# VectorE step order in the pipelined cross-attention kernel: the residual split of x relative to the score and softmax work

A Trainium2 kernel in raw Bass, reviewed for correctness before it was run.

## The reference

~~~python
import numpy as np
import jax
import jax.numpy as jnp
def _softmax(x, axis=-1):
    return jax.nn.softmax(x, axis=axis)
def _gelu(x):
    return jax.nn.gelu(x, approximate=True)
def _silu(x):
    return jax.nn.silu(x)
def _sigmoid(x):
    return jax.nn.sigmoid(x)
def _layernorm(x, axis=-1, eps=1e-05):
    m = jnp.mean(x, axis=axis, keepdims=True)
    v = jnp.var(x, axis=axis, keepdims=True)
    return (x - m) / jnp.sqrt(v + eps)
def _scatter_add(tgt, idx, src, axis=0):
    return tgt.at[idx].add(src)
def _segment_sum(src, seg, n):
    return jax.ops.segment_sum(src, seg, n)
kernel_name = 'mk_xattn_seq_d1_seqx_r2_015b94'
def setup_inputs(seed: int=0):
    np.random.seed(seed)
    _w = jnp.asarray
    def _rec_inputs():
        import jax
        import jax.numpy as jnp
        _rk = jax.random.key(seed)
        x = -0.0001108 + 0.9999 * jax.random.normal(jax.random.fold_in(_rk, 1), (2, 2048, 640), jnp.float32)
        _lenS = 2048 - jax.random.randint(jax.random.fold_in(_rk, 7), (2,), 0, max(1, 2048 // 4) + 1, jnp.int32)
        _lenS2 = 77 - jax.random.randint(jax.random.fold_in(_rk, 8), (2,), 0, max(1, 77 // 4) + 1, jnp.int32)
        _ctx_2048P = jax.random.normal(jax.random.fold_in(_rk, 11), (2, 16, 1024), jnp.float32)
        _ctx_2048c = jax.random.dirichlet(jax.random.fold_in(_rk, 511), 0.3 * jnp.ones((16,), jnp.float32), (2, 77))
        _ctx_2048t = jnp.einsum('bsk,bkd->bsd', _ctx_2048c, _ctx_2048P)
        _ctx_2048t = _ctx_2048t * jax.lax.rsqrt(jnp.mean(jnp.square(_ctx_2048t)) + 1e-12) * 0.953939
        ctx_2048 = -0.000395056 + 1.00006 * (_ctx_2048t + 0.3 * jax.random.normal(jax.random.fold_in(_rk, 611), (2, 77, 1024), jnp.float32))
        return (x, ctx_2048)
    x, ctx_2048 = _rec_inputs()
    def _L0_xattn_setup():
        import jax, jax.numpy as jnp
        import numpy as np
        NUM_HEADS = 20
        TEXT_LEN = 77
        IP_SCALE = 1.0
        def _attend(q, k, v, sm_scale):
            scores = jnp.einsum('bhsd,bhld->bhsl', q, k) * sm_scale
            probs = jax.nn.softmax(scores, axis=-1)
            return jnp.einsum('bhsl,bhld->bhsd', probs, v)
        def _split_heads(x, h):
            b, s, c = x.shape
            return x.reshape(b, s, h, c // h).transpose(0, 2, 1, 3)
        def _merge_heads(x):
            b, h, s, d = x.shape
            return x.transpose(0, 2, 1, 3).reshape(b, s, h * d)
        key = jax.random.key(seed)
        ks = jax.random.split(key, 8)
        B, S, C, CC, L = (8, 2048, 640, 1024, TEXT_LEN + 4)
        sd_q = 1.0 / np.sqrt(C)
        sd_kv = 1.0 / np.sqrt(CC)
        return {'hidden_states': jax.random.normal(ks[0], (B, S, C), jnp.float32), 'encoder_hidden_states': jax.random.normal(ks[1], (B, L, CC), jnp.float32), 'Wq': jax.random.normal(ks[2], (C, C), jnp.float32) * sd_q, 'Wk': jax.random.normal(ks[3], (C, CC), jnp.float32) * sd_kv, 'Wv': jax.random.normal(ks[4], (C, CC), jnp.float32) * sd_kv, 'Wk_ip': jax.random.normal(ks[5], (C, CC), jnp.float32) * sd_kv, 'Wv_ip': jax.random.normal(ks[6], (C, CC), jnp.float32) * sd_kv, 'Wo': jax.random.normal(ks[7], (C, C), jnp.float32) * sd_q, 'bo': jnp.zeros((C,), jnp.float32)}
    _L0_xattn_all = _L0_xattn_setup()
    _L0_xattn_in = {k: v for k, v in _L0_xattn_all.items() if k in ('Wq', 'Wk', 'Wv', 'Wk_ip', 'Wv_ip', 'Wo', 'bo')}
    del _L0_xattn_all
    return {'x': x, 'ctx_2048': ctx_2048, 'L0_xattn_Wq': _L0_xattn_in['Wq'], 'L0_xattn_Wk': _L0_xattn_in['Wk'], 'L0_xattn_Wv': _L0_xattn_in['Wv'], 'L0_xattn_Wk_ip': _L0_xattn_in['Wk_ip'], 'L0_xattn_Wv_ip': _L0_xattn_in['Wv_ip'], 'L0_xattn_Wo': _L0_xattn_in['Wo'], 'L0_xattn_bo': _L0_xattn_in['bo']}
def reference(x, ctx_2048, L0_xattn_Wq, L0_xattn_Wk, L0_xattn_Wv, L0_xattn_Wk_ip, L0_xattn_Wv_ip, L0_xattn_Wo, L0_xattn_bo):
    import jax
    import jax.numpy as jnp
    def _L0_xattn_ref(hidden_states, encoder_hidden_states, Wq, Wk, Wv, Wk_ip, Wv_ip, Wo, bo):
        import jax, jax.numpy as jnp
        import numpy as np
        NUM_HEADS = 20
        TEXT_LEN = 77
        IP_SCALE = 1.0
        def _attend(q, k, v, sm_scale):
            scores = jnp.einsum('bhsd,bhld->bhsl', q, k) * sm_scale
            probs = jax.nn.softmax(scores, axis=-1)
            return jnp.einsum('bhsl,bhld->bhsd', probs, v)
        def _split_heads(x, h):
            b, s, c = x.shape
            return x.reshape(b, s, h, c // h).transpose(0, 2, 1, 3)
        def _merge_heads(x):
            b, h, s, d = x.shape
            return x.transpose(0, 2, 1, 3).reshape(b, s, h * d)
        residual = hidden_states
        B, S, C = hidden_states.shape
        H = NUM_HEADS
        D = C // H
        sm_scale = 1.0 / jnp.sqrt(jnp.asarray(D, hidden_states.dtype))
        text = encoder_hidden_states[:, :TEXT_LEN, :]
        ip = encoder_hidden_states[:, TEXT_LEN:, :]
        q = _split_heads(hidden_states @ Wq.T, H)
        k = _split_heads(text @ Wk.T, H)
        v = _split_heads(text @ Wv.T, H)
        out_text = _merge_heads(_attend(q, k, v, sm_scale))
        k_ip = _split_heads(ip @ Wk_ip.T, H)
        v_ip = _split_heads(ip @ Wv_ip.T, H)
        out_ip = _merge_heads(_attend(q, k_ip, v_ip, sm_scale))
        out = out_text + IP_SCALE * out_ip
        out = out @ Wo.T + bo
        return out + residual
    x = _L0_xattn_ref(x, ctx_2048, L0_xattn_Wq, L0_xattn_Wk, L0_xattn_Wv, L0_xattn_Wk_ip, L0_xattn_Wv_ip, L0_xattn_Wo, L0_xattn_bo)
    return x
_drawn_inputs = setup_inputs
def setup_inputs(seed=0):
    import zlib
    import numpy as np
    out = dict(_drawn_inputs(seed))
    spreads = {'L0_xattn_bo': (0.0, 0.1)}
    factors = {}
    for name, (base, spread) in spreads.items():
        noise = np.random.default_rng([zlib.crc32(name.encode()), seed]).standard_normal(out[name].shape)
        drawn = base * np.exp(spread * noise) if base else spread * noise
        out[name] = jnp.asarray(drawn.astype(out[name].dtype))
    for name, factor in factors.items():
        out[name] = (out[name] * factor).astype(out[name].dtype)
    return out
~~~

## The kernel before

This version deadlocked:

~~~text
DeadlockException: Deadlock detected!
simulate(): machine quiescent with 10 timeline(s) still parked — deadlock:
  core 0 I-1425: parked on SemWait { wait: SyncWait { sync_type: semaphore, id: 141, ant_name: Some("plo_dve"), wait_mode: sem_ge_imm, wait_value: Some(4), wait_reg: None }, receive_overhead_ns: 8 }
  core 0 I-1427: parked on DeviceAcquire { device: Engine { engine: Activation, component: WAIT_STAGE }, role: OTHER, parts: DeviceParts { mask: 65535, mode: 0 } }
  core 0 I-1429: parked on DeviceAcquire { device: Engine { engine: Activation, component: WAIT_STAGE }, role: OTHER, parts: DeviceParts { mask: 65535, mode: 0 } }
  core 0 I-142: parked on SemWait { wait: SyncWait { sync_type: semaphore, id: 137, ant_name: Some("mT_copied"), wait_mode: sem_ge_imm, wait_value: Some(5), wait_reg: None }, receive_overhead_ns: 0 }
  core 0 I-3031: parked on SemWait { wait: SyncWait { sync_type: semaphore, id: 125, ant_name: Some("xhi_done"), wait_mode: sem_ge_imm, wait_value: Some(9), wait_reg: None }, receive_overhead_ns: 7 }
  core 0 I-3033: parked on DeviceAcquire { device: Engine { engine: DVE, component: WAIT_STAGE }, role: OTHER, parts: DeviceParts { mask: 65535, mode: 0 } }
  core 0 I-4537: parked on DeviceAcquire { device: Engine { engine: PE, component: WAIT_STAGE }, role: OTHER, parts: DeviceParts { mask: 65535, mode: 0 } }
[cut]
~~~

~~~python
import numpy as np
from contextlib import ExitStack
import concourse.bass as bass
from concourse import mybir
F32 = mybir.dt.float32
F32R = mybir.dt.float32r
F16 = mybir.dt.float16
ALU = mybir.AluOpType
ACT = mybir.ActivationFunctionType
AX_X = mybir.AxisListType.X
HEADS = 20
P = 128
TB = 512
MM32 = 3
def xattn_kernel(nc, x, ctx, wq, wk, wv, wo, bo, out):
    NB, _, G, _ = x.shape
    C = G * P
    HG = HEADS // G
    D = C // HEADS
    CC = ctx.shape[1]
    BL = ctx.shape[2]
    B = 2
    L = BL // B
    BPB = NB // B
    NU = NB * G
    TT = TB // P
    SCALE = float(D) ** -0.5
    TINY = 1e-30
    RS = 3
    KR = 3 * D + 1
    def split(u):
        return u // G, u % G
    def slot_uses(u):
        t, g = split(u)
        per_block = len([h for h in range(G) if h % RS == g % RS])
        return per_block * t + g // RS + 1
    def slot_before(u):
        g = u % G
        return next(v for v in range(u - 1, u - 2 * G, -1) if v % G % RS == g % RS)
    def out_tile(s):
        t, g = split(s)
        t, k = (t - 1, g - 1) if g >= 1 else (t - 2, G - 1)
        return (t, k) if 0 <= t < NB else None
    def x_split_at(s):
        t, g = split(s)
        return t + 1 if g == 3 and 0 <= t < NB - 1 else None
    def attn_split_at(s):
        t, g = split(s)
        return t - 1 if g == 0 and 1 <= t <= NB else None
    STEPS = range(-2, NU + G + 2)
    DVE_CHUNKS, POOL_CHUNKS = (1, 3), (0, 2, 4)
    DVE_HEADS, POOL_HEADS = (0,), (1, 2, 3)
    with ExitStack() as stack:
        def sb(name, shape, dt, into=stack):
            return into.enter_context(nc.sbuf_tensor(name, shape, dt))
        def sem(name):
            return stack.enter_context(nc.semaphore(name))
        wq_hi = sb("wq_hi", [P, G, C], F32R)
        wq_lo = sb("wq_lo", [P, G, C], F32R)
        wo_hi = sb("wo_hi", [P, G, C], F32R)
        wo_lo = sb("wo_lo", [P, G, C], F32R)
        k_packed = sb("k_packed", [P, G, HG, BL], F32R)
        k_diag = sb("k_diag", [P, G, B, HG * L], F32R)
        v_hi = sb("v_hi", [L, B, C], F16)
        v_lo = sb("v_lo", [L, B, C], F16)
        v_scale = sb("v_scale", [P, G], F32)
        v_inv = sb("v_inv", [P, G], F32)
        bias = sb("bias", [P, G], F32)
        ident = sb("ident", [P, P], F32)
        ones = sb("ones", [L, D], F16)
        x_f = sb("x_f", [P, G, TB], F32)
        x_hi = sb("x_hi", [P, G, TB], F32R)
        x_lo = sb("x_lo", [P, G, TB], F32R)
        q_hi = sb("q_hi", [P, RS, TB], F32R)
        q_lo = sb("q_lo", [P, RS, TB], F32R)
        q_packed = sb("q_packed", [P, RS, HG, TB], F32R)
        mx = sb("mx", [P, RS, HG, TT], F32)
        mxT = sb("mxT", [HG * TT, RS, P], F32R)
        early = ExitStack()
        stage_a = sb("stage_a", [P, CC, C], F32, early)
        stage_b = sb("stage_b", [P, CC, C], F32, early)
        ctx_sb = sb("ctx_sb", [P, CC, BL], F32, early)
        vT = sb("vT", [P, G, BL], F32, early)
        k_hi = sb("k_hi", [P, G, BL], F32R, early)
        k_lo = sb("k_lo", [P, G, BL], F32R, early)
        early.close()
        p_f = sb("p_f", [L, 2, TB], F32)
        p_hi = sb("p_hi", [L, HG, TB], F16)
        p_lo = sb("p_lo", [L, HG, TB], F16)
        rden = sb("rden", [P, TB], F32)
        attn = sb("attn", [P, G, TB], F32)
        attn_hi = sb("attn_hi", [P, G, TB], F32R)
        attn_lo = sb("attn_lo", [P, G, TB], F32R)
        x_res = sb("x_res", [P, RS, TB], F32)
        out_sb = sb("out_sb", [P, RS, TB], F32)
        def bank(name):
            return stack.enter_context(nc.psum_tensor(name, [P, 512], F32))
        ps_q, ps_o, ps_pv, ps_den = bank("ps_q"), bank("ps_o"), bank("ps_pv"), bank("ps_den")
        ps_s = [bank("ps_s0"), bank("ps_s1")]
        ps_m = [bank("ps_m0"), bank("ps_m1")]
        ps_v = [ps_s[0], ps_s[1], ps_pv, ps_den]
        ps_mT = ps_m[0][0:HG * TT, 512 - P:512]
        wq_in, wk_in, wv_in, wo_in, ctx_in, bias_in = (sem(n) for n in (
            "wq_in", "wk_in", "wv_in", "wo_in", "ctx_in", "bias_in"))
        wq_hi_done, wq_lo_done, wo_hi_done, wo_lo_done = (sem(n) for n in (
            "wq_hi_done", "wq_lo_done", "wo_hi_done", "wo_lo_done"))
        zero_done, const_done, diag_done, kpack_in = (sem(n) for n in ("zero_done", "const_done", "diag_done", "kpack_in"))
        kproj_done, khi_done, klo_done = (sem(n) for n in ("kproj_done", "khi_done", "klo_done"))
        vproj_done, vmax_done, vinv_done, vT_done, vtr_done, vhi_done, vlo_done = (sem(n) for n in (
            "vproj_done", "vmax_done", "vinv_done", "vT_done", "vtr_done", "vhi_done", "vlo_done"))
        x_in, xhi_done, xlo_dve, xlo_pool = sem("x_in"), sem("xhi_done"), sem("xlo_dve"), sem("xlo_pool")
        q_done, qhi_done, qlo_done = sem("q_done"), sem("qhi_done"), sem("qlo_done")
        pack_in = [sem(f"pack_in{i}") for i in range(RS)]
        PACK = 16 * (2 * HG + 1)
        ms_done, max_done, mT_done, mT_copied = sem("ms_done"), sem("max_done"), sem("mT_done"), sem("mT_copied")
        s_done, pf_done, phi_done = sem("s_done"), sem("pf_done"), sem("phi_done")
        plo_dve, plo_pool = sem("plo_dve"), sem("plo_pool")
        packhi_done = sem("packhi_done")
        pv_done, rden_done, norm_done = sem("pv_done"), sem("rden_done"), sem("norm_done")
        ahi_done, alo_dve, alo_pool = sem("ahi_done"), sem("alo_dve"), sem("alo_pool")
        o_done, outs_done = sem("o_done"), sem("outs_done")
        res_in = [sem(f"res_in{i}") for i in range(RS)]
        out_in = [sem(f"out_in{i}") for i in range(RS)]
        block = stack.enter_context(nc.Block())
        @block.sync
        def _(sp):
            sp.dma_start(stage_a[:, 0:G, :], wq).then_inc(wq_in, 16)
            sp.dma_start(x_f[:, :, :], x[0]).then_inc(x_in, 16)
            sp.dma_start(ctx_sb[:, :, :], ctx).then_inc(ctx_in, 16)
            sp.dma_start(stage_b[:, :, :], wk).then_inc(wk_in, 16)
            sp.dma_start(bias[:, :], bo).then_inc(bias_in, 16)
            sp.wait_ge(wq_hi_done, G)
            sp.wait_ge(wq_lo_done, G)
            sp.dma_start(stage_a[:, :, :], wv).then_inc(wv_in, 16)
            sp.wait_ge(kproj_done, G)
            sp.dma_start(stage_b[:, 0:G, :], wo).then_inc(wo_in, 16)
            sp.wait_ge(khi_done, G)
            sp.wait_ge(klo_done, G)
            for i in range(HG):
                for row, src in ((0, k_hi), (D, k_hi), (2 * D, k_lo)):
                    sp.dma_start(k_packed[row:row + D, :, i, :].bitcast(F32),
                                 src[D * i:D * (i + 1), :, :].bitcast(F32)).then_inc(kpack_in, 16)
            def load_x(t):
                sp.wait_ge(xhi_done, G * t)
                sp.wait_ge(xlo_dve, len(DVE_CHUNKS) * t)
                sp.wait_ge(xlo_pool, len(POOL_CHUNKS) * t)
                sp.dma_start(x_f[:, :, :], x[t]).then_inc(x_in, 16)
            def load_max(u):
                t, g = split(u)
                sp.wait_ge(mT_copied, u + 1)
                if slot_before(u) >= 0:
                    sp.wait_ge(s_done, HG * (slot_before(u) + 1))
                sp.dma_start(q_packed[3 * D:KR, g % RS, :, :].bitcast(F32).rearrange("o i (a c) -> o (i a) c", c=P),
                             mxT[:, g % RS, :].bitcast(F32)).then_inc(pack_in[g % RS], 16)
            def pack_q(u):
                t, g = split(u)
                if slot_before(u) >= 0:
                    sp.wait_ge(s_done, HG * (slot_before(u) + 1))
                sp.wait_ge(qhi_done, u + 1)
                for row, src, done in ((2 * D, q_hi, None), (D, q_lo, qlo_done)):
                    if done is not None:
                        sp.wait_ge(done, u + 1)
                    for i in range(HG):
                        sp.dma_start(q_packed[row:row + D, g % RS, i, :].bitcast(F32),
                                     src[D * i:D * (i + 1), g % RS, :].bitcast(F32)).then_inc(pack_in[g % RS], 16)
            for s in STEPS:
                if 0 <= s + 1 < NU:
                    load_max(s + 1)
                if 0 <= s + 2 < NU:
                    pack_q(s + 2)
                if s % G == 3 and 0 <= s // G + 2 < NB:
                    load_x(s // G + 2)
        @block.gpsimd
        def _(pool):
            nc.gpsimd.memset(k_diag[:, :, :, :].bitcast(F32), 0.0).then_inc(const_done, 1)
            pool.wait_ge(const_done, 1)
            nc.gpsimd.memset(k_packed[3 * D:KR, :, :, :].bitcast(F32), -1.0).then_inc(const_done, 1)
            pool.wait_ge(const_done, 2)
            nc.gpsimd.memset(ones[:, :], 1.0).then_inc(const_done, 1)
            pool.wait_ge(const_done, 3)
            nc.gpsimd.memset(ident[:, :], 0.0).then_inc(zero_done, 1)
            pool.wait_ge(zero_done, 1)
            nc.gpsimd.affine_select(out=ident[:, :], in_=ident[:, :], compare_op=ALU.not_equal, fill=1.0,
                                    base=0, pattern=[[-1, P]], channel_multiplier=1).then_inc(const_done, 1)
            def x_low(t, chunks):
                for c in chunks:
                    pool.wait_ge(xhi_done, G * t + c + 1)
                    nc.gpsimd.tensor_tensor(x_lo[:, c, :], x_f[:, c, :], x_hi[:, c, :].bitcast(F32),
                                            ALU.subtract).then_inc(xlo_pool, 1)
            def p_low(u, i):
                pool.wait_ge(phi_done, HG * u + i + 1)
                pool.wait_ge(pf_done, HG * u + i + 1)
                if u >= 1:
                    pool.wait_ge(pv_done, u)
                nc.gpsimd.tensor_tensor(p_lo[:, i, :], p_f[:, i % 2, :], p_hi[:, i, :],
                                        ALU.subtract).then_inc(plo_pool, 1)
            x_low(0, POOL_CHUNKS)
            pool.wait_ge(wo_in, 16)
            for c in range(G):
                pool.wait_ge(wo_hi_done, c + 1)
                nc.gpsimd.tensor_tensor(wo_lo[:, c, :], stage_b[:, c, :], wo_hi[:, c, :].bitcast(F32),
                                        ALU.subtract).then_inc(wo_lo_done, 1)
            for s in STEPS:
                xt, at = x_split_at(s), attn_split_at(s)
                if xt is not None:
                    x_low(xt, POOL_CHUNKS[:2])
                if 0 <= s < NU:
                    p_low(s, 1)
                    p_low(s, 2)
                if xt is not None:
                    x_low(xt, POOL_CHUNKS[2:])
                if 0 <= s < NU:
                    p_low(s, 3)
                if at is not None:
                    for c in POOL_CHUNKS:
                        pool.wait_ge(ahi_done, G * at + c + 1)
                        nc.gpsimd.tensor_tensor(attn_lo[:, c, :], attn[:, c, :], attn_hi[:, c, :].bitcast(F32),
                                                ALU.subtract).then_inc(alo_pool, 1)
        @block.scalar
        def _(act):
            def x_high(t, chunks):
                act.wait_ge(x_in, 16 * (t + 1))
                if t >= 1:
                    act.wait_ge(q_done, G * t)
                for c in chunks:
                    nc.scalar.copy(x_hi[:, c, :], x_f[:, c, :]).then_inc(xhi_done, 1)
            act.wait_ge(wq_in, 16)
            for c in range(G):
                nc.scalar.copy(wq_hi[:, c, :], stage_a[:, c, :]).then_inc(wq_hi_done, 1)
            x_high(0, range(G))
            def q_high(u):
                t, g = split(u)
                act.wait_ge(q_done, u + 1)
                if slot_before(u) >= 0:
                    act.wait_ge(s_done, HG * (slot_before(u) + 1))
                nc.scalar.copy(q_hi[:, g % RS, :], ps_q[:, :]).then_inc(qhi_done, 1)
                act.wait_ge(qhi_done, u + 1)
                for i in range(HG):
                    nc.scalar.copy(q_packed[0:D, g % RS, i, :],
                                   q_hi[D * i:D * (i + 1), g % RS, :].bitcast(F32)).then_inc(packhi_done, 1)
            def start_k():
                for g in range(G):
                    act.wait_ge(kproj_done, g + 1)
                    nc.scalar.copy(k_hi[:, g, :], ps_s[g % 2][:, 0:BL]).then_inc(khi_done, 1)
                act.wait_ge(const_done, 1)
                act.wait_ge(khi_done, G)
                for i in range(HG):
                    for b in range(B):
                        rows = slice(D * i, D * (i + 1))
                        nc.scalar.copy(k_diag[rows, :, b, L * i:L * (i + 1)],
                                       k_hi[rows, :, L * b:L * (b + 1)].bitcast(F32)).then_inc(diag_done, 1)
            def start_v():
                for g in range(G):
                    act.wait_ge(vtr_done, B * (g + 1))
                    nc.scalar.copy(v_hi[:, :, P * g:P * (g + 1)],
                                   ps_v[g % 4][0:L, 0:B * P].rearrange("l (b c) -> l b c", b=B)).then_inc(vhi_done, 1)
            def split_wo():
                act.wait_ge(wo_in, 16)
                for c in range(G):
                    nc.scalar.copy(wo_hi[:, c, :], stage_b[:, c, :]).then_inc(wo_hi_done, 1)
            def attn_high(t, chunks):
                for c in chunks:
                    act.wait_ge(norm_done, G * t + c + 1)
                    if t >= 1:
                        act.wait_ge(o_done, G * t)
                    nc.scalar.copy(attn_hi[:, c, :], attn[:, c, :]).then_inc(ahi_done, 1)
            def exponentials(u, i):
                n = HG * u + i
                act.wait_ge(s_done, n + 1)
                if n >= 2:
                    before = n - 2
                    if before % HG in DVE_HEADS:
                        act.wait_ge(plo_dve, before // HG + 1)
                    else:
                        act.wait_ge(plo_pool, len(POOL_HEADS) * (before // HG) + POOL_HEADS.index(before % HG) + 1)
                nc.scalar.activation(p_f[:, i % 2, :], ps_s[i % 2][0:L, :], ACT.Exp,
                                     scale=SCALE).then_inc(pf_done, 1)
                if u >= 1:
                    act.wait_ge(pv_done, u)
                nc.scalar.activation(p_hi[:, i, :], ps_s[i % 2][0:L, :], ACT.Exp,
                                     scale=SCALE).then_inc(phi_done, 1)
            for s in STEPS:
                if s == 0:
                    act.wait_ge(wo_lo_done, G)
                    act.wait_ge(vlo_done, G)
                    act.wait_ge(kpack_in, 16 * 3 * HG)
                xt, at = x_split_at(s), attn_split_at(s)
                if 0 <= s < NU:
                    exponentials(s, 0)
                    exponentials(s, 1)
                if xt is not None:
                    x_high(xt, range(0, 3))
                if out_tile(s - 1) is not None:
                    t, k = out_tile(s - 1)
                    act.wait_ge(outs_done, G * t + k + 1)
                    act.dma_start(out[t, k], out_sb[:, k % RS, :]).then_inc(out_in[k % RS], 16)
                if 0 <= s < NU:
                    exponentials(s, 2)
                if xt is not None:
                    x_high(xt, range(3, G))
                if at is not None:
                    attn_high(at, (0, 1))
                if 0 <= s < NU:
                    exponentials(s, 3)
                if 0 <= s + 1 < NU:
                    g = (s + 1) % G
                    act.wait_ge(mT_done, s + 2)
                    if slot_before(s + 1) >= 0:
                        act.wait_ge(s_done, HG * (slot_before(s + 1) + 1))
                    nc.scalar.copy(mxT[:, g % RS, :], ps_mT).then_inc(mT_copied, 1)
                if at is not None:
                    attn_high(at, (2, 3))
                if out_tile(s + 1) is not None:
                    t, k = out_tile(s + 1)
                    n = G * t + k
                    if slot_before(n) >= 0:
                        act.wait_ge(outs_done, slot_before(n) + 1)
                    else:
                        act.wait_ge(phi_done, 1)
                    act.dma_start(x_res[:, k % RS, :], x[t, :, k, :]).then_inc(res_in[k % RS], 16)
                if 0 <= s + 2 < NU:
                    q_high(s + 2)
                if at is not None:
                    attn_high(at, (4,))
                if s == -2:
                    start_k()
                    start_v()
                    split_wo()
            for i in range(RS):
                act.wait_ge(out_in[i], 16 * NB * len([k for k in range(G) if k % RS == i]))
        @block.vector
        def _(dve):
            dve.wait_ge(wq_in, 16)
            for c in range(G):
                dve.wait_ge(wq_hi_done, c + 1)
                nc.vector.tensor_tensor(wq_lo[:, c, :], stage_a[:, c, :], wq_hi[:, c, :].bitcast(F32),
                                        ALU.subtract).then_inc(wq_lo_done, 1)
            def q_low(u):
                t, g = split(u)
                dve.wait_ge(qhi_done, u + 1)
                nc.vector.tensor_tensor(q_lo[:, g % RS, :], ps_q[:, :], q_hi[:, g % RS, :].bitcast(F32),
                                        ALU.subtract).then_inc(qlo_done, 1)
            def start_k():
                for g in range(G):
                    dve.wait_ge(khi_done, g + 1)
                    nc.vector.tensor_tensor(k_lo[:, g, :], ps_s[g % 2][:, 0:BL], k_hi[:, g, :].bitcast(F32),
                                            ALU.subtract).then_inc(klo_done, 1)
            def start_v():
                for g in range(G):
                    dve.wait_ge(vproj_done, g + 1)
                    nc.vector.tensor_reduce(v_scale[:, g:g + 1], ps_v[(g + 2) % 4][:, 0:BL], AX_X, ALU.max,
                                            apply_absolute_value=True).then_inc(vmax_done, 1)
                    dve.wait_ge(vmax_done, 3 * g + 1)
                    nc.vector.tensor_scalar(v_scale[:, g:g + 1], v_scale[:, g:g + 1], TINY, None,
                                            ALU.max).then_inc(vmax_done, 1)
                    dve.wait_ge(vmax_done, 3 * g + 2)
                    nc.vector.reciprocal(v_inv[:, g:g + 1], v_scale[:, g:g + 1]).then_inc(vmax_done, 1)
                    dve.wait_ge(vmax_done, 3 * g + 3)
                    nc.vector.tensor_scalar(vT[:, g, :], ps_v[(g + 2) % 4][:, 0:BL], v_inv[:, g:g + 1], None,
                                            ALU.mult).then_inc(vT_done, 1)
                for g in range(G):
                    dve.wait_ge(vhi_done, g + 1)
                    nc.vector.tensor_tensor(v_lo[:, :, P * g:P * (g + 1)],
                                            ps_v[g % 4][0:L, 0:B * P].rearrange("l (b c) -> l b c", b=B),
                                            v_hi[:, :, P * g:P * (g + 1)], ALU.subtract).then_inc(vlo_done, 1)
                dve.wait_ge(bias_in, 16)
            def reduce_max(u, tt):
                g = u % G
                dve.wait_ge(ms_done, TT * u + tt + 1)
                if slot_before(u) >= 0:
                    dve.wait_ge(mT_done, slot_before(u) + 1)
                nc.vector.tensor_reduce(mx[:, g % RS, :, tt],
                                        ps_m[tt % 2][:, 0:HG * L].rearrange("p (h k) -> p h k", k=L),
                                        AX_X, ALU.max).then_inc(max_done, 1)
            def invert_den(u, half):
                cols = slice(TB // 2 * half, TB // 2 * (half + 1))
                nc.vector.reciprocal(rden[:, cols], ps_den[:, cols]).then_inc(rden_done, 1)
            def normalise(u):
                t, g = split(u)
                dve.wait_ge(rden_done, 2 * (u + 1))
                if t >= 1:
                    dve.wait_ge(ahi_done, G * t)
                    dve.wait_ge(alo_dve, len(DVE_CHUNKS) * t)
                    dve.wait_ge(alo_pool, len(POOL_CHUNKS) * t)
                nc.vector.scalar_tensor_tensor(attn[:, g, :], ps_pv[:, :], v_scale[:, g:g + 1], rden[:, :],
                                               ALU.mult, ALU.mult).then_inc(norm_done, 1)
            def p_low(u, i):
                dve.wait_ge(phi_done, HG * u + i + 1)
                dve.wait_ge(pf_done, HG * u + i + 1)
                nc.vector.tensor_tensor(p_lo[:, i, :], p_f[:, i % 2, :], p_hi[:, i, :],
                                        ALU.subtract).then_inc(plo_dve, 1)
            def x_low(t):
                for c in DVE_CHUNKS:
                    dve.wait_ge(xhi_done, G * t + c + 1)
                    nc.vector.tensor_tensor(x_lo[:, c, :], x_f[:, c, :], x_hi[:, c, :].bitcast(F32),
                                            ALU.subtract).then_inc(xlo_dve, 1)
            def attn_low(t, c):
                dve.wait_ge(ahi_done, G * t + c + 1)
                nc.vector.tensor_tensor(attn_lo[:, c, :], attn[:, c, :], attn_hi[:, c, :].bitcast(F32),
                                        ALU.subtract).then_inc(alo_dve, 1)
            def finish_out(t, k):
                n = G * t + k
                dve.wait_ge(o_done, n + 1)
                dve.wait_ge(res_in[k % RS], 16 * slot_uses(n))
                if slot_before(n) >= 0:
                    dve.wait_ge(out_in[k % RS], 16 * (slot_uses(n) - 1))
                nc.vector.scalar_tensor_tensor(out_sb[:, k % RS, :], ps_o[:, :], bias[:, k:k + 1],
                                               x_res[:, k % RS, :], ALU.add, ALU.add).then_inc(outs_done, 1)
            x_low(0)
            for s in STEPS:
                xt, at = x_split_at(s), attn_split_at(s)
                if 0 <= s + 1 < NU:
                    reduce_max(s + 1, 0)
                    reduce_max(s + 1, 1)
                if 0 <= s - 1 < NU:
                    dve.wait_ge(pv_done, s)
                    invert_den(s - 1, 0)
                if xt is not None:
                    x_low(xt)
                if 0 <= s + 1 < NU:
                    reduce_max(s + 1, 2)
                    reduce_max(s + 1, 3)
                if 0 <= s < NU:
                    p_low(s, 0)
                if 0 <= s - 1 < NU:
                    invert_den(s - 1, 1)
                    normalise(s - 1)
                if out_tile(s) is not None:
                    finish_out(*out_tile(s))
                if at is not None:
                    attn_low(at, 1)
                if 0 <= s + 2 < NU:
                    q_low(s + 2)
                if at is not None:
                    attn_low(at, 3)
                if s == -2:
                    start_k()
                    start_v()
        @block.tensor
        def _(pe):
            def project(ps, w_hi, w_lo, a_hi, a_lo, k, part, ready=None):
                for c in part:
                    if ready is not None:
                        ready(c)
                    for n, (w, a) in enumerate(((w_hi, a_hi), (w_lo, a_hi), (w_hi, a_lo))):
                        last = nc.tensor.matmul(ps[:, :], w[:, c, P * k:P * (k + 1)], a[:, c, :],
                                                start=(c == 0 and n == 0), stop=(c == G - 1 and n == MM32 - 1))
                return last
            def wait_chunk(hi, lo_dve, lo_pool, t, c):
                pe.wait_ge(hi, G * t + c + 1)
                if c in DVE_CHUNKS:
                    pe.wait_ge(lo_dve, len(DVE_CHUNKS) * t + DVE_CHUNKS.index(c) + 1)
                else:
                    pe.wait_ge(lo_pool, len(POOL_CHUNKS) * t + POOL_CHUNKS.index(c) + 1)
            def project_q(u):
                t, g = split(u)
                def ready(c):
                    if u == 0:
                        pe.wait_ge(wq_hi_done, c + 1)
                        pe.wait_ge(wq_lo_done, c + 1)
                    if g == 0:
                        wait_chunk(xhi_done, xlo_dve, xlo_pool, t, c)
                if u >= 1:
                    pe.wait_ge(qlo_done, u)
                project(ps_q, wq_hi, wq_lo, x_hi, x_lo, g, range(G), ready).then_inc(q_done, 1)
            def project_ctx(w, ps, g):
                for c in range(CC):
                    last = nc.tensor.matmul(ps[:, 0:BL], w[:, c, P * g:P * (g + 1)], ctx_sb[:, c, :],
                                            start=(c == 0), stop=(c == CC - 1))
                return last
            def start_k():
                pe.wait_ge(wk_in, 16)
                pe.wait_ge(ctx_in, 16)
                for g in range(G):
                    if g >= 2:
                        pe.wait_ge(klo_done, g - 1)
                    project_ctx(stage_b, ps_s[g % 2], g).then_inc(kproj_done, 1)
            def start_v():
                pe.wait_ge(wv_in, 16)
                for g in range(G):
                    if g < 4:
                        pe.wait_ge(klo_done, min(G, 4 + g))
                    else:
                        pe.wait_ge(vT_done, g - 3)
                    project_ctx(stage_a, ps_v[(g + 2) % 4], g).then_inc(vproj_done, 1)
                pe.wait_ge(const_done, 4)
                pe.wait_ge(vT_done, G)
                for g in range(G):
                    if g >= 4:
                        pe.wait_ge(vlo_done, g - 3)
                    for b in range(B):
                        nc.tensor.transpose(ps_v[g % 4][0:L, P * b:P * (b + 1)], vT[:, g, L * b:L * (b + 1)],
                                            ident[:, :]).then_inc(vtr_done, 1)
            def max_scores(u, tt):
                t, g = split(u)
                pe.wait_ge(qhi_done, u + 1)
                if tt >= 2:
                    pe.wait_ge(max_done, TT * u + tt - 1)
                elif u >= 1:
                    pe.wait_ge(max_done, TT * (u - 1) + tt + 3)
                    pe.wait_ge(mT_copied, u)
                nc.tensor.matmul(ps_m[tt % 2][:, 0:HG * L], q_hi[:, g % RS, P * tt:P * (tt + 1)],
                                 k_diag[:, g, t // BPB, :], start=True, stop=True).then_inc(ms_done, 1)
            def transpose_max(u):
                pe.wait_ge(max_done, TT * (u + 1))
                nc.tensor.transpose(ps_mT, mx[:, u % G % RS, :, :].rearrange("p i t -> p (i t)"),
                                    ident[:, :]).then_inc(mT_done, 1)
            def scores(u, i):
                t, g = split(u)
                b = t // BPB
                if i == 0:
                    pe.wait_ge(pack_in[g % RS], PACK * slot_uses(u))
                    pe.wait_ge(packhi_done, HG * (u + 1))
                if HG * u + i >= 2:
                    pe.wait_ge(phi_done, HG * u + i - 1)
                nc.tensor.matmul(ps_s[i % 2][0:L, :], k_packed[0:KR, g, i, L * b:L * (b + 1)],
                                 q_packed[0:KR, g % RS, i, :], start=True, stop=True).then_inc(s_done, 1)
            def values(u):
                t, g = split(u)
                b = t // BPB
                pe.wait_ge(phi_done, HG * (u + 1))
                pe.wait_ge(plo_dve, len(DVE_HEADS) * (u + 1))
                pe.wait_ge(plo_pool, len(POOL_HEADS) * (u + 1))
                if u >= 1:
                    pe.wait_ge(norm_done, u)
                for n, (v, p) in enumerate(((v_hi, p_hi), (v_lo, p_hi), (v_hi, p_lo))):
                    for i in range(HG):
                        nc.tensor.matmul(ps_pv[D * i:D * (i + 1), :], v[:, b, P * g + D * i:P * g + D * (i + 1)],
                                         p[:, i, :], start=(n == 0), stop=(n == 2), tile_position=(0, D * i))
                for n, p in enumerate((p_hi, p_lo)):
                    for i in range(HG):
                        last = nc.tensor.matmul(ps_den[D * i:D * (i + 1), :], ones[:, :], p[:, i, :],
                                                start=(n == 0), stop=(n == 1), tile_position=(0, D * i))
                last.then_inc(pv_done, 1)
            def project_out(t, k, part):
                n = G * t + k
                def ready(c):
                    if k == 0:
                        wait_chunk(ahi_done, alo_dve, alo_pool, t, c)
                if part[0] == 0 and n >= 1:
                    pe.wait_ge(outs_done, n)
                last = project(ps_o, wo_hi, wo_lo, attn_hi, attn_lo, k, part, ready)
                if part[-1] == G - 1:
                    last.then_inc(o_done, 1)
            for s in STEPS:
                if s == 0:
                    pe.wait_ge(vlo_done, G)
                    pe.wait_ge(kpack_in, 16 * 3 * HG)
                if s == -1:
                    pe.wait_ge(diag_done, HG * B)
                if s == G + 1:
                    pe.wait_ge(wo_hi_done, G)
                    pe.wait_ge(wo_lo_done, G)
                max_unit = s + 1 if 0 <= s + 1 < NU else None
                tile = out_tile(s)
                if 0 <= s - 1 < NU:
                    values(s - 1)
                if max_unit is not None:
                    max_scores(max_unit, 0)
                    max_scores(max_unit, 1)
                if 0 <= s < NU:
                    scores(s, 0)
                    scores(s, 1)
                if tile is not None:
                    project_out(*tile, range(0, 3))
                if max_unit is not None:
                    max_scores(max_unit, 2)
                    max_scores(max_unit, 3)
                if 0 <= s < NU:
                    scores(s, 2)
                if tile is not None:
                    project_out(*tile, range(3, G))
                if 0 <= s < NU:
                    scores(s, 3)
                if max_unit is not None:
                    transpose_max(max_unit)
                if 0 <= s + 2 < NU:
                    project_q(s + 2)
                if s == -2:
                    start_k()
                    start_v()
def kernel(x, ctx_2048, L0_xattn_Wq, L0_xattn_Wk, L0_xattn_Wv, L0_xattn_Wk_ip, L0_xattn_Wv_ip, L0_xattn_Wo,
           L0_xattn_bo):
    import concourse.bacc as bacc
    from concourse.bass_utils import run_bass_kernel_spmd
    Bn, S, C = x.shape
    _, L, CC = ctx_2048.shape
    G = C // P
    NB = Bn * S // TB
    def w_layout(w):
        w = np.asarray(w)
        return np.ascontiguousarray(w.reshape(w.shape[0], -1, P).transpose(2, 1, 0))
    arrays = {
        "x": np.ascontiguousarray(np.asarray(x).reshape(NB, TB, G, P).transpose(0, 3, 2, 1)),
        "ctx": w_layout(np.asarray(ctx_2048).reshape(Bn * L, CC)),
        "wq": w_layout(L0_xattn_Wq),
        "wk": w_layout(L0_xattn_Wk),
        "wv": w_layout(L0_xattn_Wv),
        "wo": w_layout(L0_xattn_Wo),
        "bo": np.ascontiguousarray(np.asarray(L0_xattn_bo).reshape(G, P).T),
    }
    nc = bacc.Bacc("TRN2", target_bir_lowering=False, num_devices=1)
    aps = [nc.dram_tensor(f"in_{n}", a.shape, mybir.dt.from_np(a.dtype), kind="ExternalInput").ap()
           for n, a in arrays.items()]
    out = nc.dram_tensor("out", (NB, G, P, TB), F32, kind="ExternalOutput").ap()
    xattn_kernel(nc, *aps, out)
    r = run_bass_kernel_spmd(nc, [{f"in_{n}": a for n, a in arrays.items()}], core_ids=[0])
    got = r.results[0]["out"]
    return got.transpose(0, 3, 1, 2).reshape(Bn, S, C)
~~~

## The change

The kernel runs cross-attention as a software pipeline over 40 units (8 token blocks by 5 channel groups) on five hand-synchronised engines. The earlier order on VectorE closed a cycle with ScalarE: `x_low(xt)` waited for x chunks that ScalarE splits only after an exponential that itself waits for VectorE's `p_low(s, 0)`. The change issues all four `reduce_max` calls and `p_low(s, 0)` first and `x_low(xt)` after them. VectorE then matches ScalarE's order, and nothing else moves.

~~~diff
--- before.py
+++ after.py
@@ -414,15 +414,15 @@
                     reduce_max(s + 1, 1)
                 if 0 <= s - 1 < NU:
                     dve.wait_ge(pv_done, s)
                     invert_den(s - 1, 0)
-                if xt is not None:
-                    x_low(xt)
                 if 0 <= s + 1 < NU:
                     reduce_max(s + 1, 2)
                     reduce_max(s + 1, 3)
                 if 0 <= s < NU:
                     p_low(s, 0)
+                if xt is not None:
+                    x_low(xt)
                 if 0 <= s - 1 < NU:
                     invert_den(s - 1, 1)
                     normalise(s - 1)
                 if out_tile(s) is not None:
~~~

## The check

The check is the build for the chip, then a run in the instruction-level simulator with its race detector on. The run must end, and the outputs must be finite and agree with the reference within bounds. The ways it can end:

A. it passes
B. a data race: two accesses to the same memory (SBUF, PSUM or DRAM) that nothing orders, a PSUM bank conflict among them
C. a semaphore race: a wait that different increments can meet, or an increment or clear that is not ordered with a wait and can change what the wait sees
D. deadlock or hang: instructions wait on each other for ever, whether the build finds the cycle, the simulator stops, or the run times out
E. NaN or inf turns up in an output or on the way
F. wrong values: finite, but they differ from the reference by more than the check allows
G. a read of memory that was never written or still holds another tile's data, or an access out of bounds
H. the build refuses the kernel: no space, an operand or instruction that the hardware rules do not allow, or a check of the builder such as low-precision accumulation
I. the chip stops the program with an error

## The review, before the run

**The reported cycle.** ScalarE waited for `plo_dve >= 4`, which is `exponentials(3, 2)` waiting for `p_low(3, 0)`. VectorE waited for `xhi_done >= 9`, which is `x_low(1)` at chunk 3 (5+3+1). ScalarE issues `x_high(xt, range(3, G))` after `exponentials(s, 2)`, so the two blocked each other. In the new order `p_low(3, 0)` needs only `phi_done` and `pf_done` of head (3,0). It then raises `plo_dve` to 4, `exponentials(3, 2)` runs, and chunks 3 and 4 follow.

**Does the new place close another cycle?** `x_low` now precedes `invert_den(s-1, 1)`, `normalise(s-1)` and `finish_out`, so ScalarE must reach `x_high(3..4)` without them.
- `exponentials(s, 2)` needs `scores(s, 2)`. Before that, PE runs `values(s-1)`, which waits for `norm_done >= s-1`, i.e. `normalise(s-2)` from VectorE's previous step.
- PE's `project_out` first part waits for `outs_done >= n`, also from the previous step.
- `max_scores(s+1, 2)` and `max_scores(s+1, 3)` need `reduce_max(s+1, 0)` and `reduce_max(s+1, 1)`, both ahead of `x_low`.
- ScalarE's output DMA waits for the tile of step s-1.
- `x_high` needs `q_done >= 5t`, met by `project_q(s+1)` in PE step s-1. `load_x(t)` was issued five steps earlier.

**GpSimd in the same step.** Chunks 0 and 2 need `x_high(0..2)`, issued after `exponentials(s, 1)`. Chunk 4 comes after `p_low(s, 2)` and before `p_low(s, 3)`. `exponentials(s, 3)` needs only `p_low(s, 1)`. No cycle.

**Steps never reached before (5 to 46) deserve the least trust.**
- At s=5(t+1), `attn_high(t, (0, 1))` waits for `o_done >= 5t`. `project_out(t-1, 4)` finishes after `scores(s, 2)` and before `scores(s, 3)`, and ScalarE stands between exponentials 2 and 3. PE needs nothing from ScalarE there.
- `attn_high(4)` needs `normalise(5t+4)`, which is in the same VectorE step, ahead of `attn_low`.
- Block t's normalisation waits for `ahi_done` 5t, `alo_dve` 2t and `alo_pool` 3t, all raised in step 5t. Its first use is in step 5t+1.
- Output tiles run from s=6 to 45. The last DMA is issued at s=46, and STEPS ends at 46.

**Counts.** `PACK` is 16·9=144: eight copies from `pack_q` and one from `load_max`. The next use of a slot waits for `s_done` of `slot_before`, so no later copy can meet an earlier wait. `slot_uses` gives 2, 2 and 1 uses per block for slots 0, 1 and 2. `res_in` and `out_in` have one transfer in flight per slot, and slot 0 ends at 256. Compute semaphores each have one producing engine.

**Reuse.**
- `x_lo`: PE's old reads are covered by `q_done`, then ScalarE, then `xhi_done`.
- `x_f`: `load_x` waits for all three consumer counts, independently of VectorE order.
- `attn_hi` and `attn_lo`: protected by `o_done` and by the normalise waits.
- `p_lo` on VectorE: ordered through ScalarE's `pv_done` wait before `phi_done`.
- The early staging area under `p_f`, `x_res` and the rest: ScalarE at s=0 waits for `wo_lo_done`, `vlo_done` and `kpack_in`. Other writers follow ScalarE's semaphores.

**PSUM.**
- `ps_mT` shares bank `ps_m[0]` with the max scores. The transpose waits for `max_done` 4(u+1), and the next `max_scores` waits for `mT_copied`.
- ScalarE then VectorE read `ps_q` in turn through `qhi_done`.
- `ps_pv` and `ps_den` hold four interleaved groups in four quadrants. The Trainium skill's page "PSUM — Partial Sum Buffer" gives clearing per bank and quadrant, so the `start` flags do not hurt each other.
- `ps_o` is protected by `outs_done`.

**Numerics and layout.** The three packed products plus the −1 row give score minus approximate maximum, and the error in the maximum cancels in the softmax. `(i a) c` matches the transposed `(i t)`. The fp16 hi/lo parts feed numerator and denominator alike. The layouts of weights, bias, residual and output agree with the host transposes. Rows 0..96 of both packed operands are written.

**Build.** The same instructions in another order had already reached the simulator.

The residual risk is a hidden fault in the attention-split and output path, which the earlier run did not reach.

Chances: A 82%, B 5%, C 2%, D 4%, E 1%, F 4%, G 1%, H 0.5%, I 0.5%.

Forecast: A.

## The result

The version passed the check.

## Why

**The cycle that was there.** Of the parked waits printed, two form the cycle, and their values name the places.
- `plo_dve` at 4 is `act.wait_ge(plo_dve, before // HG + 1)` with `before` = 12, so n = 14. That is `exponentials(3, 2)`.
- `xhi_done` at 9 is 5·1 + 3 + 1, the wait for chunk 3 in `x_low(1)`.

In ScalarE's code, `exponentials(s, 2)` stands before `x_high(xt, range(3, G))`. In VectorE's old code, `x_low(xt)` stood before `p_low(s, 0)`. So ScalarE waited for a `p_low(3, 0)` that VectorE held behind `x_low(1)`, and VectorE waited for a chunk that ScalarE held behind `exponentials(3, 2)`.

**Why the new order ends.** `p_low(3, 0)` waits for `phi_done` and `pf_done` at 13, raised by `exponentials(3, 0)`. That exponential needs `plo_pool` at 8 (`p_low(2, 2)`) and `pv_done` at 3, and `values(2)` needs `norm_done` at 2. All of the VectorE and GpSimd work behind these values stands in step 2 or earlier. The `reduce_max(4, ...)` calls that stand ahead of `p_low(3, 0)` need max scores that TensorE issues before `scores(3, 2)`, so they do not wait for `exponentials(3, 2)` either. `plo_dve` then reaches 4, `exponentials(3, 2)` runs, and chunks 3 and 4 follow. The other x-split steps (8, 13, up to 33) have the same relations.

**The place is bounded on both sides.** These slips were not run; they follow from the code.
- With `x_low(xt)` directly above `p_low(s, 0)`, still below all `reduce_max` calls, the same cycle remains.
- With `x_low(xt)` below `q_low(s + 2)`, another closes at s = 3. `q_low(5)` would wait for `qhi_done` at 6, `q_high(5)` for `q_done` at 6, and `project_q(5)` for `xlo_dve` at 3, which `x_low(1)` raises.

**Work behind x_low.** `invert_den(s - 1, 1)`, `normalise(s - 1)` and `finish_out` come after `x_low`, as they did in the old order. Their consumers on TensorE (`pe.wait_ge(norm_done, u)`, `pe.wait_ge(outs_done, n)`) belong to the next step. ScalarE's `outs_done` waits in step s name tiles of step s-1 or before, and its `norm_done` waits stand in the attention-split steps, where no x is split. So nothing that `x_low` waits for depends on them.

**Reuse of the x buffers.** The move weakens no guard. `load_x` counts `xhi_done`, `xlo_dve` and `xlo_pool` before it refills `x_f`. `act.wait_ge(q_done, G * t)` keeps the new split of x behind TensorE's last reads, and `x_low` follows through `xhi_done`. The `xlo_dve` wait is a second guard: on the same queue `pack_q(s + 2)` stands just before `load_x`, and its `qhi_done` wait is met only after `project_q` of that block's first unit, which itself waits for the block's `x_low` calls.

**The attention split.** At s = 5(t+1) with t ≥ 1, `attn_high(t, (0, 1))` waits for `o_done` at 5t. TensorE raises it in `project_out(t-1, 4)`, which stands before `scores(s, 3)`, while ScalarE stands before `exponentials(s, 3)`. TensorE therefore needs nothing that ScalarE still holds. Had the second part of `project_out` stood after `scores(s, 3)`, that wait alone would still be met, since those scores need only `exponentials(s, 1)`. This spot has slack.

**What the evidence settles.** The failed run and the passing run differ only in this order, so the order decides the deadlock. The passing run also covers the end of step 3 and everything later on ScalarE and VectorE, including all output tiles, with the race detector on. It does not show how close the values came to the bounds, or what each single wait contributes, since no run leaves one out.

## On a chip

The Trainium skill's page "ScalarE: Activation LUTs" reports `Exp` errors of up to 165 ULP measured on inputs in [1, 2), and nothing shown says how much room the check's bounds leave. No run on a chip is shown, so timing and completion there are not known.

## The review in hindsight

The review was right. The deciding step was to turn the parked values into code places ("`exponentials(3, 2)` waiting for `p_low(3, 0)`" and chunk 3 of `x_low(1)`). It then asked the reverse question: "ScalarE must reach `x_high(3..4)` without" the VectorE work that comes after `x_low`, in the old order as in the new. Following TensorE and GpSimd through the same step showed that each value needed from VectorE comes from an earlier step or from code above `x_low`.

It also rightly went on to the trips that the deadlock had hidden. A small flaw is the heading "Steps never reached before (5 to 46)". ScalarE and VectorE were both parked inside step 3, so the rest of step 3 and all of step 4 were also unproven on those engines. The argument for step 3 covers most of that gap. It did not test how far down `x_low` could go: below `q_low(s + 2)` another cycle would close.

## What to carry to other kernels

When a deadlock is cured by moving one call on an in-order engine, turn each parked wait value into a unit and a trip, and write down what stands before the waiter and the holder on their own engines. Then check the new place from both sides: what the moved call now waits behind, and what now waits behind it. Walk the later trips as well, because an earlier deadlock says nothing about code it never reached.
